# A change to a kernel

A Trainium2 kernel in raw Bass. Each change is traced through the code before it is run; then its result is given, and at the end why.

## The inputs

The reference program's inputs, by name, type and shape:

~~~text
L0_attn_x: float32 [8, 256, 128]
L0_attn_Wq: float32 [128, 1024]
L0_attn_Wk: float32 [128, 1024]
L0_attn_Wv: float32 [128, 256]
L0_attn_Wo: float32 [256, 128]
L0_attn_Wg: float32 [128, 8]
L0_attn_bg: float32 [8]
L0_attn_Wog: float32 [128, 256]
L0_ffn_weight: float32 [128, 128]
L0_ffn_bias: float32 [128]
L1_attn_q_w: float32 [128, 128]
L1_attn_q_b: float32 [128]
L1_attn_k_w: float32 [128, 128]
L1_attn_k_b: float32 [128]
L1_attn_v_w: float32 [128, 128]
L1_attn_v_b: float32 [128]
L1_attn_o_w: float32 [128, 128]
L1_attn_o_b: float32 [128]
L1_ffn_router_w: float32 [128, 16]
L1_ffn_wg_r: float32 [16, 128, 32]
L1_ffn_wu_r: float32 [16, 128, 32]
L1_ffn_wd_r: float32 [16, 32, 128]
L1_ffn_wg_s: float32 [2, 128, 64]
L1_ffn_wu_s: float32 [2, 128, 64]
L1_ffn_wd_s: float32 [2, 64, 128]
~~~

## The kernel

This version passes the check below. Parts that the changes do not touch are left out, as marked.

~~~python
from contextlib import ExitStack
import concourse.bass as bass
from concourse import mybir
ALU = mybir.AluOpType
ACT = mybir.ActivationFunctionType
AX = mybir.AxisListType
# ... lines 7 to 13 stand in the diff
H, DV = 8, 32
GATE_NORM = 16.0
G2 = H * DV // P
HPB = P // DV
NH, HD = 16, 8
QG = 4
HW = 16
NE, ME = 16, 32
NBLK = 5
EPB = P // ME
EPS = 1e-5
FLT_MAX = 3.4028234663852886e38
FP8_MAX = 448.0
STEPS = 4
def lif_thresholds():
# ... lines 29 to 38 left out
    for want in range(1, STEPS + 1):
# ... lines 40 to 46 left out
        steps.append(float(lo))
# ... lines 48 to 52 left out
class Chain:
    def __init__(self, eng, sem, index, per):
        self.eng, self.sem, self.index, self.per, self.k = eng, sem, index, per, 0
    def link(self, ins):
        self.k += 1
        ins.then_inc(self.sem, 1)
    def meet(self):
        self.eng.wait_ge(self.sem, self.index * self.per + self.k)
    def __call__(self, ins, met=None):
        self.link(ins)
        value = self.index * self.per + self.k
        if met is None:
            self.eng.wait_ge(self.sem, value)
        else:
            wait_apart(self.eng, self.sem, value, met)
    def end(self):
        assert self.k == self.per, f"{self.k} links, {self.per} counted on"
def fused_layers(nc, a, out):
    x_dram = a["x"].rearrange("b (c p) d -> b p c d", p=P)
    out_dram = out.rearrange("b (c p) d -> b p c d", p=P)
    with ExitStack() as ctx:
        def sb(name, shape, dt=F32):
            return ctx.enter_context(nc.sbuf_tensor(name, shape, dt))
        def sem(name):
            return ctx.enter_context(nc.semaphore(name))
        wqT = sb("wqT", [P, H, P]); wkT = sb("wkT", [P, H, P])
        wvg = sb("wvg", [P, H * DV + H]); wog = sb("wog", [P, H * DV]); wo = sb("wo", [P, G2, D])
# ... lines 80 to 82 left out
        ffw = sb("ffw", [P, D])
# ... lines 84 to 87 left out
        ident, later, upto = cst[:, 0:P], cst[:, P:2 * P], cst[:, 2 * P:3 * P]
        gmask = cst[:, 3 * P:3 * P + 4]
        signs = cst[:, 3 * P + 4:3 * P + 6]
        head_of = cst[:, 3 * P + 6:3 * P + 6 + H]
        esel = sb("esel", [3 * NE, (NBLK - 1) * P])
        identb = sb("identb", [P, P], BF16)
        shut = sb("shut", [P, P], BF16)
        eselb = sb("eselb", [3 * NE, (NBLK - 1) * P], BF16)
        amat = sb("amat", [P, H, P])
# ... lines 97 to 102 left out
        lp = sb("lp", [P, B * C, P], BF16)
        lpT = sb("lpT", [P, B * C, P], BF16); fromT = sb("fromT", [P, B * C, P], BF16)
# ... lines 105 to 107 left out
        sw = sb("sw", [P, 4]); sx = sb("sx", [P, 4]); scl = sb("scl", [P, 1])
# ... lines 109 to 126 left out
        aT = sb("aT", [P, S])
        arA = sb("arA", [P, C, D]); abn = sb("abn", [P, C, 6]); amv = sb("amv", [P, C, 2]); ars = sb("ars", [P, 2, C])
        crA = sb("crA", [P, 2, C, D]); cbn = sb("cbn", [P, C, 6]); cmv = sb("cmv", [P, C, 2]); crs = sb("crs", [P, 2, C])
        drA = sb("drA", [P, C, D]); dbn = sb("dbn", [P, C, 6]); dmv = sb("dmv", [P, C, 2]); drs = sb("drs", [P, 2, C])
        x3T = sb("x3T", [P, 2, S]); cr = sb("cr", [P, C, D])
        lg = sb("lg", [P, 5, C, NE]); ls = sb("ls", [P, 4, C]); m8 = sb("m8", [P, C, 8]); two8 = sb("two8", [P, C, 8])
        comb = sb("comb", [P, C, NE])
        comb3 = sb("comb3", [P, C, 3, NE], BF16); crest = sb("crest", [P, C, NE])
        cT = sb("cT", [3 * NE, S], BF16); cB = sb("cB", [P, NBLK - 1, S])
        th = sb("th", [P, 2, S]); ha = sb("ha", [P, 2, S]); hb = sb("hb", [P, NBLK, S]); hc = sb("hc", [P, NBLK, S])
        yo = sb("yo", [P, 2, C, D])
        bank = [ctx.enter_context(nc.psum_tensor(f"bank{i}", [P, 512], F32)) for i in range(8)]
        wqk_in = sem("wqk_in"); w_in = sem("w_in"); w2_in = sem("w2_in"); c_in = sem("c_in"); cst_in = sem("cst_in")
# ... lines 140 to 147 stand in the diff
        xT_sb = sem("xT_sb"); g_sb = sem("g_sb"); d_sb = sem("d_sb"); we_sb = sem("we_sb"); og_sb = sem("og_sb")
        st_sb = sem("st_sb"); v_sb = sem("v_sb"); p_sb = sem("p_sb"); oT_sb = sem("oT_sb"); r1_sb = sem("r1_sb")
        cum_ps = sem("cum_ps"); lp_sb = sem("lp_sb"); lp_ps = sem("lp_ps"); to_sb = sem("to_sb"); lpT_sb = sem("lpT_sb"); lpT2_sb = sem("lpT2_sb"); vw_sb = sem("vw_sb")
        mv_sb = sem("mv_sb"); rstd_sb = sem("rstd_sb"); c_oT = sem("c_oT"); c_ln = sem("c_ln"); c_pow = sem("c_pow")
        q8_sb = sem("q8_sb"); q8T_ps = sem("q8T_ps"); q8T_sb = sem("q8T_sb"); f_ps = sem("f_ps"); f_rd = sem("f_rd")
        x2_sb = sem("x2_sb"); x2T_ps = sem("x2T_ps"); x2T_sb = sem("x2T_sb"); qk_ps = sem("qk_ps"); qk_sb = sem("qk_sb")
        vv_ps = sem("vv_ps"); vv_sb = sem("vv_sb"); qk_n = sem("qk_n"); km_sb = sem("km_sb"); va_sb = sem("va_sb"); xo_sb = sem("xo_sb")
        sc_ps = sem("sc_ps"); e_sb = sem("e_sb"); pv_ps = sem("pv_ps"); tr_sb = sem("tr_sb"); aT_sb = sem("aT_sb")
        w_ps = sem("w_ps"); w_rd = sem("w_rd"); x3_sb = sem("x3_sb"); x3T_ps = sem("x3T_ps"); x3T_sb = sem("x3T_sb")
        lg_ps = sem("lg_ps"); lg_rd = sem("lg_rd"); lge = sem("lge"); cmb_sb = sem("cmb_sb"); cT_ps = sem("cT_ps")
        cT_sb = sem("cT_sb"); cB_ps = sem("cB_ps"); cB_sb = sem("cB_sb"); up_ps = sem("up_ps"); th_sb = sem("th_sb")
        hb_sb = sem("hb_sb"); hc_sb = sem("hc_sb"); dn_ps = sem("dn_ps"); dn_rd = sem("dn_rd"); yo_sb = sem("yo_sb")
        out_done = sem("out_done"); yo_free = sem("yo_free")
        amv_sb = sem("amv_sb"); ars_sb = sem("ars_sb"); cmv_sb = sem("cmv_sb"); crs_sb = sem("crs_sb")
        dmv_sb = sem("dmv_sb")
        k_q = sem("k_q"); k_a = sem("k_a"); k_lif = sem("k_lif"); k_n = sem("k_n"); k_c = sem("k_c")
        k_top = sem("k_top"); k_up = sem("k_up"); k_d = sem("k_d")
        c3_sb = sem("c3_sb"); k_c3 = sem("k_c3"); k_pa = sem("k_pa"); k_pc = sem("k_pc"); k_pd = sem("k_pd"); k_fin = sem("k_fin")
# ... lines 166 to 187 left out
        def up_bank(i, k):
            return (7, 0, 1, 2, 3)[k] if alone(i) else (7, 6, 7, 7, 6)[k]
        def spread_bank(i, k):
            return 5 if k == 1 and alone(i - 1) else 6
        def parts(i):
            if isinstance(i, int):
                return tuple(0 <= n < B for n in (i + 1, i, i - 1, i - 2))
            return True, True, True, True
        @block.sync
        def _(sp):
            sp.dma_start(cst[:], a["cst"]).then_inc(cst_in, 16)
            for k in range(2):
                sp.dma_start(xg(k), x_dram[k * B // 2:(k + 1) * B // 2].rearrange("b p c d -> p (b c) d")).then_inc(x0_in[k], 16)
# ... lines 201 to 206 stand in the diff
            def load(b, par, p1, p2):
                if p2:
                    sp.wait_ge(r1_sb, b - 1)
                sp.dma_start(xs[:, par], x_dram[bass.ds(b, 1)].rearrange("a p c d -> p (a c) d")).then_inc(x_in[par], 16)
            batches(sp, load)
            def store(b, par, p1, p2):
                sp.wait_ge(yo_sb, b + 1)
                sp.dma_start(out_dram[bass.ds(b, 1)].rearrange("a p c d -> p (a c) d"), yo[:, par]).then_inc(out_done, 16)
                sp.wait_ge(out_done, b * 16 + 16)
                sp.sem_inc(yo_free, 1)
            sp.sem_inc(yo_free, 2)
            batches(sp, store)
        @block.tensor
        def _(pe):
            pe.wait_ge(cst_in, 16)
            def x_transposes(k):
                pe.wait_ge(x0_in[k // (B // 4)], 16)
                for c in range(2 * C):
# ... lines 225 to 238 stand in the diff
                pe.wait_ge(x0T_sb, k + 1)
                for c in range(2 * C * k, 2 * C * (k + 1)):
# ... lines 241 to 260 stand in the diff
                    for g in range(G2):
                        for j in range(HPB):
                            h = g * HPB + j
                            ins = nc.tensor.matmul(bank[6][DV * j:DV * (j + 1), (c * G2 + g) * P:(c * G2 + g + 1) * P],
                                                   vs[:, par, c, h * DV:(h + 1) * DV], pp[:, c, h, :], start=True, stop=True)
            def across(b, par):
                pe.wait_ge(st_sb, b + 1)
                for g in range(G2):
                    for j in range(HPB):
                        h = g * HPB + j
                        ins = nc.tensor.matmul(bank[7][DV * j:DV * (j + 1), g * P:(g + 1) * P],
                                               st[:, h * DV:(h + 1) * DV], gT[:, par, h, P:S], start=True, stop=True)
                ins.then_inc(o_ps, 1)
            def out_proj(b):
                pe.wait_ge(oT_sb, b + 1)
                for c in range(C):
                    for g in range(G2):
                        ins = nc.tensor.matmul(bank[7][:, (2 + c) * P:(3 + c) * P], oT[:, g, c * P:(c + 1) * P], wo[:, g, :],
                                               start=(g == 0), stop=(g == G2 - 1))
                ins.then_inc(y_ps, 1)
            def attn(b, par, p1, p2):
# ... lines 282 to 287 stand in the diff
                ins.then_inc(v_ps, 1)
                if p1:
                    pe.wait_ge(og_sb, b)
# ... lines 291 to 300 stand in the diff
                        pe.wait_ge(g_sb, b * 4 + r - 1)
                    for k in range(2):
                        ins = nc.tensor.matmul(bank[5 - r % 2][:, k * S:(k + 1) * S], amat[:, 2 * r + k, :], xT[:, par, :],
                                               start=True, stop=True)
                    ins.then_inc(g_ps, 1)
                def decay(c):
                    if p1 or c:
                        pe.wait_ge(d_sb, b * 2 + c)
                    chunk = bass.ds(b * 2 + c, 1)
                    pe.wait_ge(to_sb, b * 2 + c + 1)
                    for k in range(2):
                        nc.tensor.matmul(bank[2 + k][:, :], fromT[:, chunk, :].rearrange("p a s -> p (a s)"),
                                         toT[:, c, 4 * k:4 * k + 4, :], start=True, stop=True)
                        ins = nc.tensor.matmul(bank[2 + k][:, :].rearrange("p (h t) -> p h t", h=4)[:, :, 0:P // 2],
                                               identb[0:P // 2, :], shut[0:P // 2, 0:P // 2].unsqueeze(1).to_broadcast([P // 2, 4, P // 2]),
                                               start=False, stop=True, skip_group_check=True)
                    ins.then_inc(ax_ps, 1)
                def scores(c):
                    if p1 or c:
                        pe.wait_ge(p_sb, b * 2 + c)
                    for k in range(2):
                        ins = nc.tensor.matmul(bank[k][:, :], xT[:, par, c * P:(c + 1) * P],
# ... lines 323 to 335 stand in the diff
                nc.tensor.matmul(bank[7][:, 256:256 + H], fromT[:, bass.ds(b * 2, 1), :].rearrange("p a s -> p (a s)"),
                                 toT[:, 0, :, P - 1], start=True, stop=True)
                for g in range(G2):
                    ins = nc.tensor.matmul(bank[7][:, g * P:(g + 1) * P], headv[:, g * P:(g + 1) * P],
                                           lpT[:, bass.ds(b * 2 + 1, 1), :].rearrange("p a t -> p (a t)"), start=True, stop=True)
                ins.then_inc(we_ps, 1)
# ... lines 342 to 351 stand in the diff
                pe.wait_ge(we_sb, b + 1)
                nc.tensor.matmul(bank[7][:, 0:H * DV], xs[:, par, 0, :], vw[:], start=True, stop=True).then_inc(st_ps, 1)
            batches(pe, attn)
            pe.wait_ge(og_sb, B)
# ... lines 356 to 361 stand in the diff
            def score_half(i, par, g, half_):
                for q in (2 * half_, 2 * half_ + 1):
                    for c in range(C):
                        ins = nc.tensor.matmul(bank[q][:, c * S:(c + 1) * S],
                                               km[32 * q:32 * q + 32, par, g, c * P:(c + 1) * P],
                                               qn[32 * q:32 * q + 32, par, :], start=True, stop=True)
                ins.then_inc(sc_ps, 1)
            def score(i, par, g):
                pe.wait_ge(km_sb, i * QG + g + 1)
                for half_ in range(2):
                    n = i * 8 + 2 * g + half_ - 1
                    if not (isinstance(n, int) and n < 1):
                        pe.wait_ge(e_sb, n)
# ... lines 375 to 390 left out
            def step(i, par):
                ahead, core, behind, experts = parts(i)
                aa, cc, mm = i + 1, i - 1, i - 2
                def up(k):
                    bk = up_bank(i, k)
                    for n in range(2):
                        ins = nc.tensor.matmul(bank[bk][:, n * S:(n + 1) * S], wup[:, k, n, :], x3T[:, par, :], start=True, stop=True)
# ... lines 398 to 407 left out
                if ahead:
# ... lines 409 to 413 left out
                    bt = bank[5][:, 0:P].bitcast(BF16)
                    for c in range(C):
                        ins = nc.tensor.transpose(bt[:, c * P:(c + 1) * P],
                                                  q8[:, bass.ds(aa * 2 + c, 1), :].rearrange("p a d -> p (a d)"), identb[:])
# ... lines 418 to 450 left out
                if experts:
# ... lines 452 to 456 left out
                    for c in range(C):
                        ins = nc.tensor.transpose(ct[0:3 * NE, c * P:(c + 1) * P], comb3[:, c].rearrange("p k e -> p (k e)"), identb[:])
# ... lines 459 to 463 left out
                if ahead:
# ... lines 465 to 467 left out
                    for c in range(C):
                        ins = nc.tensor.transpose(bank[5][:, c * P:(c + 1) * P], arA[:, c, :], ident)
# ... lines 470 to 499 left out
                if behind:
# ... lines 501 to 503 left out
                    for c in range(C):
                        ins = nc.tensor.transpose(bank[5][:, c * P:(c + 1) * P], crA[:, 1 - par, c, :], ident)
# ... lines 506 to 513 left out
                        ins = nc.tensor.matmul(bank[5][:, c * NE:(c + 1) * NE], x3T[:, 1 - par, c * P:(c + 1) * P], wr[:],
                                               start=True, stop=True)
                    ins.then_inc(lg_ps, 1)
                if experts:
                    pe.wait_ge(hb_sb, mm * NBLK + 5)
                    pe.wait_ge(cB_sb, mm * 2 + 2)
                    for c in range(C):
                        for k in range(NBLK):
                            if c == 0 and k:
                                pe.wait_ge(hc_sb, mm * (NBLK - 1) + k)
                            src = hc if k else hb
                            ins = nc.tensor.matmul(bank[6][:, c * P:(c + 1) * P], src[:, k, c * P:(c + 1) * P], wdn[:, k, :],
                                                   start=(k == 0), stop=(k == NBLK - 1))
                    ins.then_inc(dn_ps, 1)
# ... lines 528 to 549 stand in the diff
            nc.scalar.activation(lz[:, 3], lz[:, 0], ACT.Relu, scale=-1.0 / GATE_NORM)
            act.wait_ge(act_one, 1)
# ... lines 552 to 562 stand in the diff
                    act.wait_ge(o_ps, b - 1)
# ... lines 564 to 569 stand in the diff
                def decay(c):
                    act.wait_ge(ax_ps, b * 2 + c + 1)
                    if p1:
                        act.wait_ge(p_sb, b * 2 + c - 1)
                    for k in range(2):
# ... lines 575 to 582 stand in the diff
                    act.wait_ge(oT_sb, b)
                act.wait_ge(we_ps, b + 1)
                nc.scalar.activation(wv[:], bank[7][:, 256:256 + H], ACT.Exp)
                nc.scalar.activation(el[:], bank[7][:, 0:256].rearrange("p (g t) -> p g t", g=G2), ACT.Exp).then_inc(we_sb, 1)
                decay(1)
                act.wait_ge(og_ps, b + 1)
                nc.scalar.activation(ogt[:], bank[6][:, :].rearrange("p (g t) -> p g t", g=G2), ACT.Tanh, scale=0.5)\
                    .then_inc(og_sb, 1)
                act.wait_ge(st_ps, b + 1)
                if p1:
                    act.wait_ge(o_ps, b)
                nc.scalar.activation(st[:], bank[7][:, 0:H * DV], ACT.Copy).then_inc(st_sb, 1)
            batches(act, attn)
            def exps(i, par, g, halves=(0, 1)):
# ... lines 597 to 599 left out
                for h_ in halves:
                    act.wait_ge(sc_ps, i * 8 + 2 * g + h_ + 1)
                    for q in (2 * h_, 2 * h_ + 1):
                        ins = nc.scalar.activation(ee[:, g % 2, q], bank[q][:, :].rearrange("p (c t) -> p c t", c=C),
                                                   ACT.Exp, scale=1.0 / (STEPS * STEPS * float(HD) ** 0.5))
                    ins.then_inc(e_sb, 1)
            def step(i, par):
                ahead, core, behind, experts = parts(i)
                aa, cc, mm = i + 1, i - 1, i - 2
                def tanh(k, bk):
# ... lines 610 to 612 left out
                    nc.scalar.activation(th[:, k % 2], bank[bk][:, 0:S], ACT.Tanh, scale=0.5).then_inc(th_sb, 1)
                def spread(k):
                    act.wait_ge(cB_ps, mm * 2 + k + 1)
                    nc.scalar.activation(cB[:, 2 * k:2 * k + 2], bank[spread_bank(i, k)][:, :].rearrange("p (n t) -> p n t", n=2),
                                         ACT.Copy).then_inc(cB_sb, 1)
# ... lines 618 to 621 left out
                if ahead:
# ... lines 623 to 625 left out
                    nc.scalar.activation(q8T[:], bank[5][:, 0:P].bitcast(BF16), ACT.Copy).then_inc(q8T_sb, 1)
# ... lines 627 to 632 left out
                if experts:
# ... lines 634 to 638 left out
                    nc.scalar.activation(cT[:], bank[6][0:3 * NE, 0:P].bitcast(BF16), ACT.Copy).then_inc(cT_sb, 1)
                    spread(0)
                if ahead:
# ... lines 642 to 644 left out
                    nc.scalar.activation(x2T[:], bank[5][:, 0:S], ACT.Copy).then_inc(x2T_sb, 1)
                if core:
                    exps(i, par, 2)
                if ahead:
# ... lines 649 to 651 left out
                    for n in range(2):
                        ins = nc.scalar.activation(cur[:, n, :], bank[5][:, n * S:(n + 1) * S], ACT.Identity, bias=cols[:, n:n + 1])
# ... lines 654 to 659 left out
                if behind:
                    act.wait_ge(x3T_ps, cc + 1)
                    nc.scalar.activation(x3T[:, 1 - par], bank[5][:, 0:S], ACT.Copy).then_inc(x3T_sb, 1)
                if core:
                    exps(i, par, 3)
                if ahead:
# ... lines 666 to 668 left out
                    for g in range(QG):
                        nc.scalar.activation(km[:, 1 - par, g], kn[:], ACT.Copy, scale=gmask[:, g:g + 1]).then_inc(km_sb, 1)
                if behind:
                    act.wait_ge(k_top, cc * 6 + 2)
                    nc.scalar.activation(lg[:, 2], lg[:, 1], ACT.Exp).then_inc(lge, 1)
            steps(act, step)
        @block.gpsimd
        def _(gp):
            nc.gpsimd.memset(half[:], -0.5).then_inc(half_sb, 1)
            nc.gpsimd.memset(va[:], 0.0).then_inc(half_sb, 1)
            gp.wait_ge(half_sb, 2)
            nc.gpsimd.memset(va[:, :, :, :, HD:HD + 1], float(STEPS)).then_inc(half_sb, 1)
            gp.wait_ge(half_sb, 3)
            def take_xT(b, par, p1, p2):
                if p2:
                    wait_apart(gp, s_ps, b * 2 - 2, (half_sb, 3))
# ... lines 685 to 692 stand in the diff
                nc.gpsimd.tensor_tensor(dst, tmp, half[:, 0:C], ALU.pow).then_inc(done, 1)
            def sums_to(b, c):
                if c == 0:
                    wait_apart(gp, we_ps, b, (to_sb, 2))
                else:
                    wait_apart(gp, ax_ps, b * 2, (to_sb, 2))
                nc.gpsimd.tensor_tensor(toT[32:64, c], lpT[32:64, bass.ds(b * 2 + c, 1), :].rearrange("p a t -> p (a t)")
                                        .unsqueeze(1).to_broadcast([32, H, P]),
                                        head_of[32:64].unsqueeze(2).to_broadcast([32, H, P]), ALU.mult).then_inc(to_sb, 1)
            def norm1(b):
                wait_apart(gp, mv_sb, b + 1, (half_sb, 3))
                ch = Chain(gp, c_pow, b, 1)
                rsqrt(mv[:, :, 1], rstd[:, 0], rstd[:, 1], ch, rstd_sb)
                ch.end()
            def attn(b, par, p1, p2):
                if p1:
                    take_xT(b, par, p1, p2)
                    wait_apart(gp, xT_sb, b + 1, (lpT2_sb, 1))
                    sums_to(b, 0)
                    sums_to(b, 1)
                    wait_apart(gp, to_sb, b * 2 + 2, (lpT2_sb, 1))
                if p1:
                    norm1(b - 1)
                gp.wait_ge(we_sb, b + 1)
                gp.wait_ge(v_sb, b + 1)
                if p1:
                    gp.wait_ge(st_ps, b)
                nc.gpsimd.tensor_tensor(vw[:].rearrange("p (h v) -> p h v", h=H),
                                        vs[:, par, 0, :].rearrange("p (h v) -> p h v", h=H),
# ... lines 722 to 729 stand in the diff
                def weigh(k):
                    gp.wait_ge(hb_sb, mm * NBLK + k + 1)
                    gp.wait_ge(cB_sb, mm * 2 + (k - 1) // 2 + 1)
                    nc.gpsimd.tensor_tensor(hc[:, k], hb[:, k], cB[:, k - 1], ALU.mult).then_inc(hc_sb, 1)
                def parts_of_weights(n):
                    wait_apart(gp, cmb_sb, n + 1, (half_sb, 3))
                    ch = Chain(gp, k_c3, n, 3)
                    ch(nc.gpsimd.tensor_copy(comb3[:, :, 0], comb[:]))
                    ch(nc.gpsimd.tensor_tensor(crest[:], comb[:], comb3[:, :, 0], ALU.subtract), met=(half_sb, 3))
                    ch(nc.gpsimd.tensor_copy(comb3[:, :, 1], crest[:]))
                    nc.gpsimd.tensor_tensor(comb3[:, :, 2], crest[:], comb3[:, :, 1], ALU.subtract).then_inc(c3_sb, 1)
                    ch.end()
                if experts and not alone(i - 1):
                    parts_of_weights(mm)
                if ahead:
                    wait_apart(gp, amv_sb, aa + 1, (half_sb, 3))
                    rsqrt(amv[:, :, 1], ars[:, 0], ars[:, 1], Chain(gp, k_pa, aa, 1), ars_sb)
                if experts and not alone(i):
                    weigh(1)
                if ahead:
                    wait_apart(gp, x2_sb, aa + 1, (half_sb, 3))
                    nc.gpsimd.tensor_tensor(xa[:, bass.ds(aa * 2, 2), :], arA[:], ob_r.unsqueeze(1).to_broadcast([P, C, D]),
                                            ALU.add).then_inc(xo_sb, 1)
                if behind:
                    wait_apart(gp, cmv_sb, cc + 1, (half_sb, 3))
                    rsqrt(cmv[:, :, 1], crs[:, 0], crs[:, 1], Chain(gp, k_pc, cc, 1), crs_sb)
# ... lines 756 to 760 left out
                if experts:
                    wait_apart(gp, dmv_sb, mm + 1, (half_sb, 3))
                    ch = Chain(gp, k_pd, mm, 2)
                    ch(nc.gpsimd.tensor_scalar(drs[:, 0], dmv[:, :, 1], EPS, None, ALU.add))
                    ch(nc.gpsimd.tensor_tensor(drs[:, 1], drs[:, 0], half[:, 0:C], ALU.pow), met=(half_sb, 3))
                    ch.end()
                if experts and not (isinstance(mm, int) and mm == B - 1):
                    wait_apart(gp, yo_free, mm + 1, (half_sb, 3))
                    for c in range(C):
                        ins = nc.gpsimd.tensor_scalar(yo[:, par, c:c + 1, :], drA[:, c:c + 1, :], dmv[:, c, 0:1], drs[:, 1, c:c + 1],
                                                      ALU.subtract, ALU.mult)
                    ins.then_inc(yo_sb, 1)
            steps(gp, step)
        @block.vector
        def _(dve):
            V = nc.vector
            def quantize(ch, src, scale, y, m, dst):
                ch(V.tensor_scalar(y, src, scale, FP8_MAX, ALU.mult, ALU.min))
                ch(V.tensor_scalar(m.bitcast(U32), y.bitcast(U32), 0x7F800000, None, ALU.bitwise_and))
                ch(V.tensor_scalar(m, m, 2.0 ** -6, 1.5 * 2.0 ** 20, ALU.max, ALU.mult))
                ch(V.scalar_tensor_tensor(y, y, -FP8_MAX, m, ALU.max, ALU.add))
                return V.tensor_tensor(dst, y, m, ALU.subtract)
            def scale_of(ch, s):
                ch(V.tensor_scalar(s[:, 0:1], s[:, 1:2], 1e-12, None, ALU.max))
                ch(V.reciprocal(s[:, 1:2], s[:, 0:1]))
                ch(V.tensor_scalar(s[:, 2:3], s[:, 1:2], FP8_MAX, FP8_MAX, ALU.mult, ALU.min))
                ch.link(V.reciprocal(s[:, 3:4], s[:, 2:3]))
            one = Chain(dve, dve_one, 0, 100)
            dve.wait_ge(cst_in, 16)
            one(V.tensor_scalar(shut[:], later, -1e30, None, ALU.mult))
            one(V.memset(headv[:], 0.0))
            V.tensor_copy(headv[0:32].rearrange("p (h v) -> p h v", h=H), head_of[0:32].unsqueeze(2).to_broadcast([32, H, DV]))
            for c in range(C):
                V.tensor_copy(toT[0:P // 2, c], head_of[0:P // 2].unsqueeze(2).to_broadcast([P // 2, H, P]))
            V.tensor_copy(identb[:], ident).then_inc(ident_sb, 1)
            for c in range(C):
                V.tensor_copy(toT[P // 2:P, c], shut[P // 2:P].unsqueeze(1).to_broadcast([P // 2, H, P]))
            V.memset(two8[:], -FLT_MAX)
            one(V.memset(lp[:, :, 0:P // 2], 0.0))
            V.tensor_copy(lp[:, :, P // 2:P], ident[:, P // 2:P].unsqueeze(1).to_broadcast([P, B * C, P // 2]))
            dve.wait_ge(c_in, 32)
# ... lines 802 to 810 stand in the diff
            l32 = bank[7][:, 0:B * C * H].rearrange("p (n h) -> p n h", h=H)
            one(V.tensor_copy(lp[:, :, 0:H], l32))
            one(V.tensor_tensor(cum[:, 0], l32, lp[:, :, 0:H], ALU.subtract))
            one(V.tensor_copy(lp[:, :, H:2 * H], cum[:, 0]))
# ... lines 815 to 830 stand in the diff
                ch(ins, met=(c_in, 32))
                for c in range(C):
                    ins = V.bn_aggr(mvb[:, c, :], bnb[:, c, :])
                ins.then_inc(mv_done, 1)
            def scaled(r, mvb, rs_, rs_ready, index, to):
                dve.wait_ge(rs_ready, index + 1)
                for c in range(C):
                    ins = V.tensor_scalar(to(c), r[:, c:c + 1, :], mvb[:, c, 0:1], rs_[:, 1, c:c + 1], ALU.subtract, ALU.mult)
                return ins
            def ffn_weight():
                dve.wait_ge(wmax_all, 1)
                scale_of(one, sw)
                quantize(one, ffw[:], sw[:, 2:3], wq_t[:, 0], wq_t[:, 1], wfT[:])
                dve.wait_ge(w2_in, 16 * 6)
                V.tensor_copy(eselb[:], esel[:])
                V.tensor_scalar(wdn[:, 0, :], wdn[:, 0, :], 0.5, None, ALU.mult).then_inc(wf_sb, 1)
            def gate_out(b):
# ... lines 848 to 852 left out
                ch.link(V.tensor_tensor(t0[:], bank[7][:, 0:256].rearrange("p (g t) -> p g t", g=G2), el[:], ALU.mult))
                V.scalar_tensor_tensor(oT[:, :, 0:P], ogt[:, :, 0:P], 1.0, intra[:, 0], ALU.add, ALU.mult)
                ch.meet()
                ch(V.tensor_tensor(t1[:], t0[:], intra[:, 1], ALU.add))
                V.scalar_tensor_tensor(oT[:, :, P:S], ogt[:, :, P:S], 1.0, t1[:], ALU.add, ALU.mult).then_inc(oT_sb, 1)
                ch.end()
            def residual(b, par):
                dve.wait_ge(y_ps, b + 1)
                V.tensor_tensor(rs[:], bank[7][:, 256:512].rearrange("p (c d) -> p c d", c=C), xs[:, par], ALU.add)\
# ... lines 862 to 866 left out
            def normal(b, ch):
                ch(scaled(rs, mv, rstd, rstd_sb, b, lambda c: xa[:, bass.ds(b * 2 + c, 1), :]))
                ch.link(V.tensor_reduce(amax[:, bass.ds(b, 1)], xa[:, bass.ds(b * 2, 2), :], AX.XY, ALU.max,
                                        apply_absolute_value=True))
                ch.end()
            def attn(b, par, p1, p2):
                if p1:
                    gate_out(b - 1)
                    ch = residual(b - 1, 1 - par)
                for c in range(C):
                    dve.wait_ge(s_ps, b * 2 + c + 1)
                    dve.wait_ge(d_sb, b * 2 + c + 1)
                    for k in range(2):
                        ins = V.tensor_tensor(pp[:, c, 4 * k:4 * k + 4, :], bank[k][:, :].rearrange("p (h t) -> p h t", h=4),
                                              dd[:, c, 4 * k:4 * k + 4, :], ALU.mult)
# ... lines 882 to 887 stand in the diff
            gate_out(B - 1)
# ... lines 889 to 894 stand in the diff
            thr = lif_thresholds()
            def quant(n, b0, b1):
                y, m = (gT[:, k].rearrange("p h t -> p (h t)")[:, 0:(b1 - b0) * S].rearrange("p (c d) -> p c d", d=D)
                        for k in range(2))
                ch = Chain(dve, k_q, n, 4)
                quantize(ch, xa[:, b0 * C:b1 * C, :], sx[:, 2:3], y, m, q8[:, b0 * C:b1 * C, :]).then_inc(q8_sb, 1)
                ch.end()
            def take_ffn(aa):
                dve.wait_ge(f_ps, aa + 1)
                V.scalar_tensor_tensor(fb[:], bank[5][:, 0:S].rearrange("p (c d) -> p c d", c=C), scl[:, 0:1],
                                       fb_r.unsqueeze(1).to_broadcast([P, C, D]), ALU.mult, ALU.add).then_inc(f_rd, 1)
            def ffn_end(aa):
                if not (isinstance(aa, int) and aa < 1):
# ... lines 908 to 910 left out
            def take_v(aa):
                dve.wait_ge(vv_ps, aa + 1)
                V.tensor_tensor(cur[:, 2, :].rearrange("p (c d) -> p c d", c=C),
                                bank[5][:, 0:S].rearrange("p (c d) -> p c d", c=C),
                                vb_r.unsqueeze(1).to_broadcast([P, C, D]), ALU.add).then_inc(vv_sb, 1)
            def over(n, lo, hi):
# ... lines 917 to 919 left out
                return V.scalar_tensor_tensor(to[:, lo:hi], cur[:, lo:hi], thr[n], before[:, lo:hi], ALU.is_gt, ALU.add)
            def spikes_qk(aa, par):
# ... lines 922 to 925 left out
                V.scalar_tensor_tensor(qn[:, par], cur[:, 0], thr[3], n1[:, 0], ALU.is_gt, ALU.add)
                V.scalar_tensor_tensor(kn[:], cur[:, 1], thr[3], n1[:, 1], ALU.is_gt, ALU.add).then_inc(qk_n, 1)
            def spikes_v(aa, par):
                if not (isinstance(aa, int) and aa < 2):
                    dve.wait_ge(pv_ps, aa * 4 - 4)
                V.scalar_tensor_tensor(va[:, par, :, :, 0:HD], cur[:, 2].rearrange("p (c h d) -> p c h d", c=C, h=NH), thr[3],
                                       n1[:, 2].rearrange("p (c h d) -> p c h d", c=C, h=NH), ALU.is_gt, ALU.add)\
# ... lines 933 to 938 left out
            def attention_sum(cc):
                dve.wait_ge(w_ps, cc + 1)
                dve.wait_ge(xo_sb, cc + 1)
                V.tensor_tensor(cr[:], bank[5][:, 0:S].rearrange("p (c d) -> p c d", c=C), xa[:, bass.ds(cc * 2, 2), :], ALU.add)\
# ... lines 943 to 945 left out
            def per_token(t):
                return t.unsqueeze(2).to_broadcast([P, C, NE])
# ... lines 948 to 962 left out
            def route_pick(cc):
                dve.wait_ge(lge, cc + 1)
                V.tensor_reduce(ls[:, 0], lg[:, 2], AX.X, ALU.add)
                return V.scalar_tensor_tensor(lg[:, 3], lg[:, 4], FLT_MAX, lg[:, 2], ALU.is_ge, ALU.mult)
            def route_sum():
                return V.tensor_reduce(ls[:, 1], lg[:, 3], AX.X, ALU.add)
            def route_norm():
                return V.scalar_tensor_tensor(ls[:, 2], ls[:, 0], 1e-9, ls[:, 1], ALU.mult, ALU.add)
            def route_inverse():
                return V.reciprocal(ls[:, 3], ls[:, 2])
            def route_weights():
                V.scalar_tensor_tensor(comb[:], lg[:, 3], 0.5, per_token(ls[:, 3]), ALU.mult, ALU.mult).then_inc(cmb_sb, 1)
            def gated(cc, k, bk):
                dve.wait_ge(th_sb, cc * NBLK + k + 1)
                V.scalar_tensor_tensor(ha[:, k % 2], th[:, k % 2], 1.0, bank[bk][:, 0:S], ALU.add, ALU.mult)\
                    .then_inc(k_d, 1)
            def hidden(cc, k, bk):
                dve.wait_ge(k_d, cc * NBLK + k + 1)
                V.tensor_tensor(hb[:, k], ha[:, k % 2], bank[bk][:, S:2 * S], ALU.mult).then_inc(hb_sb, 1)
            def weigh(mm, k):
                dve.wait_ge(hb_sb, mm * NBLK + k + 1)
                dve.wait_ge(cB_sb, mm * 2 + (k - 1) // 2 + 1)
                V.tensor_tensor(hc[:, k], hb[:, k], cB[:, k - 1], ALU.mult).then_inc(hc_sb, 1)
            def expert_sum(mm, par):
# ... lines 987 to 989 left out
                V.tensor_tensor(drA[:], bank[6][:, 0:S].rearrange("p (c d) -> p c d", c=C), crA[:, par], ALU.add).then_inc(dn_rd, 1)
# ... lines 991 to 998 left out
            def step(i, par):
# ... lines 1000 to 1014 left out
                if ahead:
                    links = Chain(dve, k_a, aa, 2)
                    dve.wait_ge(f_rd, aa + 1)
                    links.link(V.tensor_tensor(qy[:], fb[:], xa[:, bass.ds(aa * 2, 2), :], ALU.add))
# ... lines 1019 to 1025 left out
                if behind:
                    heads.meet()
                    heads.link(V.tensor_tensor(on[:].rearrange("p b (s j) d -> p s b j d", s=2),
                                               tq[:, :, :, 0:HD].rearrange("p (s b) j d -> p s b j d", s=2),
                                               rd[:].rearrange("p (s b) j -> p s b j", s=2).unsqueeze(4)
                                               .to_broadcast([P, 2, C * 4, 2, HD]), ALU.mult))
# ... lines 1032 to 1149 left out
            one.meet()
            one(V.tensor_tensor(scl[:], sx[:, 3:4], sw[:, 3:4], ALU.mult))
            steps(dve, step)
def kernel(**inputs):
# ... lines 1154 to 1172 left out
    arrays = {
# ... lines 1174 to 1179 left out
        "wqT": heads(w["L0_attn_Wq"]), "wkT": heads(w["L0_attn_Wk"]),
        "wvg": np.concatenate([w["L0_attn_Wv"], w["L0_attn_Wg"]], 1),
        "wog": w["L0_attn_Wog"], "wo": blocks(w["L0_attn_Wo"]),
        "ffw": w["L0_ffn_weight"].T,
# ... lines 1184 to 1196 left out
~~~

## The check

Each version is built for the chip and then run in the instruction-level simulator with its race detector on. The run must end, and the outputs must be finite and agree with the reference within bounds. A version can fail by a data race, a semaphore race, a deadlock, NaN or inf, wrong values, a read of memory that it has not written, or a refusal by the build. The simulator fills memory that was never written with NaN and refuses most reads of bytes that still belong to an earlier tile.

## Change 1, to the kernel above

~~~diff
--- before.py
+++ after.py
@@ -7,7 +7,6 @@
 F32 = mybir.dt.float32
 BF16 = mybir.dt.bfloat16
 U32 = mybir.dt.uint32
-RMAX = bass.bass_isa.ReduceOp.max
 P = 128
 B, S, D = 8, 256, 128
 C = S // P
@@ -140,8 +139,8 @@
         x0_in = [sem("x0_in_first"), sem("x0_in_second")]; x0T_ps = sem("x0T_ps"); x0T_sb = sem("x0T_sb"); z_ps = sem("z_ps"); z_sb = sem("z_sb")
         am_ps = sem("am_ps"); am_sb = sem("am_sb"); gate = sem("gate"); la_sb = sem("la_sb"); ident_sb = sem("ident_sb")
         half_sb = sem("half_sb")
-        wmax = sem("wmax"); wmax_all = sem("wmax_all"); wf_sb = sem("wf_sb")
-        xmax = sem("xmax"); xmax_all = sem("xmax_all"); dve_one = sem("dve_one"); act_one = sem("act_one")
+        wmax = sem("wmax"); wmax_ps = sem("wmax_ps"); wmax_all = sem("wmax_all"); wf_sb = sem("wf_sb")
+        xmax = sem("xmax"); xmax_ps = sem("xmax_ps"); xmax_all = sem("xmax_all"); dve_one = sem("dve_one"); act_one = sem("act_one")
         x_in = [sem("x_in_even"), sem("x_in_odd")]
         v_ps = sem("v_ps"); g_ps = sem("g_ps"); ax_ps = sem("ax_ps"); we_ps = sem("we_ps")
         og_ps = sem("og_ps"); s_ps = sem("s_ps"); st_ps = sem("st_ps"); o_ps = sem("o_ps"); y_ps = sem("y_ps")
@@ -201,6 +200,10 @@
                 if k == 0:
                     sp.dma_start(wvg[:], a["wvg"]).then_inc(c_in, 16)
             sp.dma_start(rows[:], a["rows"]).then_inc(c_in, 16)
+            for dst, name in ((wqT, "wqT"), (wkT, "wkT")):
+                sp.dma_start(dst[:], a[name]).then_inc(wqk_in, 16)
+            for dst, name in ((wog, "wog"), (wo, "wo"), (ffw, "ffw")):
+                sp.dma_start(dst[:], a[name]).then_inc(w_in, 16)
             sp.dma_start(esel[:], a["esel"]).then_inc(w2_in, 16)
             for dst, name in ((wqkvo, "wqkvo"), (cols, "cols"), (wr, "wr"), (wup, "wup"), (wdn, "wdn")):
                 sp.dma_start(dst[:], a[name]).then_inc(w2_in, 16)
@@ -225,14 +228,7 @@
                     ins = nc.tensor.transpose(bank[k][:, c * P:(c + 1) * P],
                                               xg(k // (B // 4))[:, k % (B // 4) * 2 * C + c, :], ident)
                 ins.then_inc(x0T_ps, 1)
-            for k in range(B // 4):
-                x_transposes(k)
-            pe.wait_ge(wqk_in, 32)
-            for h in range(H):
-                ins = nc.tensor.matmul(bank[5 + h // 4][:, (h % 4) * P:(h % 4 + 1) * P], wqT[:, h, :], wkT[:, h, :],
-                                       start=True, stop=True)
-            ins.then_inc(am_ps, 1)
-            for k in range(B // 4, B // 2):
+            for k in range(B // 2):
                 x_transposes(k)
             pe.wait_ge(c_in, 32)
             for k in range(B // 2):
@@ -241,20 +237,25 @@
                     ins = nc.tensor.matmul(bank[7][:, c * H:(c + 1) * H], xTa[:, c // C, c % C * P:(c % C + 1) * P],
                                            wvg[:, H * DV:], start=True, stop=True)
             ins.then_inc(z_ps, 1)
-            pe.wait_ge(w_in, 16 * 3)
+            pe.wait_ge(wqk_in, 32)
+            for h in range(H):
+                ins = nc.tensor.matmul(bank[5 + h // 4][:, (h % 4) * P:(h % 4 + 1) * P], wqT[:, h, :], wkT[:, h, :],
+                                       start=True, stop=True)
+            ins.then_inc(am_ps, 1)
             def running_sums():
                 pe.wait_ge(la_sb, 1)
                 nc.tensor.matmul(bank[7][:, 0:B * C * H], upto, la[:].rearrange("p n h -> p (n h)"), start=True, stop=True)\
                     .then_inc(cum_ps, 1)
-            def sums_by_row():
+            def across_partitions(col, bk, ready, done):
+                pe.wait_ge(ready, 1)
+                nc.tensor.transpose(bank[bk][:, 0:P], col.to_broadcast([P, P]), ident).then_inc(done, 1)
+            def sums_by_row(k, bk):
                 pe.wait_ge(ident_sb, 1)
                 pe.wait_ge(lp_sb, 1)
-                for k in range(2):
-                    bt = bank[k][:, :].bitcast(BF16)
-                    for n in range(B):
-                        ins = nc.tensor.transpose(bt[:, n * P:(n + 1) * P], lp[:, k * B + n, :], identb[:])
-                    ins.then_inc(lp_ps, 1)
-                pe.wait_ge(lpT_sb, 2)
+                bt = bank[bk][:, :].bitcast(BF16)
+                for n in range(B):
+                    ins = nc.tensor.transpose(bt[:, n * P:(n + 1) * P], lp[:, k * B + n, :], identb[:])
+                ins.then_inc(lp_ps, 1)
             def inside(b, par):
                 pe.wait_ge(p_sb, b * 2 + 2)
                 for c in range(C):
@@ -282,6 +283,8 @@
                 pe.wait_ge(xT_sb, b + 1)
                 if p1:
                     pe.wait_ge(g_sb, b * 4)
+                if p1 and not p2:
+                    pe.wait_ge(wmax_all, 1)
                 for c in range(C):
                     ins = nc.tensor.matmul(bank[4][:, c * H * DV:(c + 1) * H * DV], xT[:, par, c * P:(c + 1) * P],
                                            wvg[:, 0:H * DV], start=True, stop=True)
@@ -291,10 +294,11 @@
                     inside(b - 1, 1 - par)
                     across(b - 1, 1 - par)
                 if not p1:
+                    running_sums()
                     pe.wait_ge(am_sb, 1)
                 for r in range(4):
                     if not p1 and r == 2:
-                        running_sums()
+                        sums_by_row(0, 0)
                     if r == 1:
                         pe.wait_ge(v_sb, b + 1)
                     if r >= 2:
@@ -323,13 +327,12 @@
                                                gT[:, par, 4 * k:4 * k + 4, c * P:(c + 1) * P], start=True, stop=True)
                     ins.then_inc(s_ps, 1)
                 if not p1:
-                    sums_by_row()
+                    sums_by_row(1, 6)
+                    pe.wait_ge(lpT_sb, 2)
                 decay(0)
                 if p1:
                     out_proj(b - 1)
                 pe.wait_ge(g_sb, b * 4 + 4)
-                if not p1:
-                    pe.wait_ge(lpT2_sb, 1)
                 scores(0)
                 if p1:
                     pe.wait_ge(r1_sb, b)
@@ -342,10 +345,15 @@
                 decay(1)
                 if p1:
                     pe.wait_ge(oT_sb, b)
+                else:
+                    pe.wait_ge(lpT2_sb, 1)
+                    pe.wait_ge(w_in, 16 * 3)
                 for g in range(G2):
                     ins = nc.tensor.matmul(bank[6][:, g * S:(g + 1) * S], wog[:, g * P:(g + 1) * P], xT[:, par, :],
                                            start=True, stop=True)
                 ins.then_inc(og_ps, 1)
+                if not p1:
+                    across_partitions(sw[:, 0:1], 4, wmax, wmax_ps)
                 scores(1)
                 pe.wait_ge(vw_sb, b + 1)
                 pe.wait_ge(x_in[par], loads(b, par))
@@ -356,6 +364,7 @@
             inside(B - 1, (B - 1) % 2)
             across(B - 1, (B - 1) % 2)
             out_proj(B - 1)
+            across_partitions(sx[:, 0:1], 0, xmax, xmax_ps)
             pe.wait_ge(wf_sb, 1)
             pe.wait_ge(w2_in, 16 * 6)
             pe.wait_ge(r1_sb, B)
@@ -528,22 +537,11 @@
             steps(pe, step)
         @block.scalar
         def _(act):
-            for dst, name in ((wqT, "wqT"), (wkT, "wkT")):
-                act.dma_start(dst[:], a[name]).then_inc(wqk_in, 16)
-            for dst, name in ((wog, "wog"), (wo, "wo"), (ffw, "ffw")):
-                act.dma_start(dst[:], a[name]).then_inc(w_in, 16)
             def take_xTa(k):
                 act.wait_ge(x0T_ps, k + 1)
                 nc.scalar.activation(xTa[:, 2 * k:2 * k + 2, :], bank[k][:, :].rearrange("p (b t) -> p b t", b=2), ACT.Copy)\
                     .then_inc(x0T_sb, 1)
-            for k in range(B // 4):
-                take_xTa(k)
-            act.wait_ge(am_ps, 1)
-            for k in range(2):
-                ins = nc.scalar.activation(amat[:, 4 * k:4 * k + 4, :], bank[5 + k][:, :].rearrange("p (h d) -> p h d", h=4),
-                                           ACT.Copy, scale=float(P) ** -0.5)
-            ins.then_inc(am_sb, 1)
-            for k in range(B // 4, B // 2):
+            for k in range(B // 2):
                 take_xTa(k)
             act.wait_ge(z_sb, 1)
             nc.scalar.activation(lz[:, 1], lz[:, 0], ACT.Abs, scale=1.0 / GATE_NORM).then_inc(act_one, 1)
@@ -552,11 +550,15 @@
             nc.scalar.activation(lz[:, 2], lz[:, 1], ACT.Exp, scale=-1.0).then_inc(act_one, 1)
             act.wait_ge(act_one, 2)
             nc.scalar.activation(lz[:, 1], lz[:, 2], ACT.Ln, bias=1.0).then_inc(gate, 1)
+            act.wait_ge(am_ps, 1)
+            for k in range(2):
+                ins = nc.scalar.activation(amat[:, 4 * k:4 * k + 4, :], bank[5 + k][:, :].rearrange("p (h d) -> p h d", h=4),
+                                           ACT.Copy, scale=float(P) ** -0.5)
+            ins.then_inc(am_sb, 1)
             def sums_by_row():
                 act.wait_ge(lp_ps, 1)
                 bt = bank[0][:, :].bitcast(BF16).rearrange("p (n t) -> p n t", n=B)
                 nc.scalar.activation(lpT[:, 0:B, :], bt, ACT.Copy).then_inc(lpT_sb, 1)
-                nc.scalar.activation(fromT[:, 0:B, :], bt, ACT.Identity, scale=signs[:, 0:1], bias=signs[:, 1:2]).then_inc(lpT_sb, 1)
             def attn(b, par, p1, p2):
                 act.wait_ge(v_ps, b + 1)
                 if p2:
@@ -564,6 +566,8 @@
                     act.wait_ge(vw_sb, b - 1)
                 nc.scalar.activation(vs[:, par], bank[4][:, :].rearrange("p (c n) -> p c n", c=C), ACT.Copy).then_inc(v_sb, 1)
                 for r in range(4):
+                    if not p1 and r == 2:
+                        sums_by_row()
                     act.wait_ge(g_ps, b * 4 + r + 1)
                     nc.scalar.activation(gT[:, par, 2 * r:2 * r + 2, :],
                                          bank[5 - r % 2][:, :].rearrange("p (h t) -> p h t", h=2), ACT.Copy).then_inc(g_sb, 1)
@@ -575,8 +579,6 @@
                         ins = nc.scalar.activation(dd[:, c, 4 * k:4 * k + 4, :],
                                                    bank[2 + k][:, :].rearrange("p (h t) -> p h t", h=4), ACT.Exp)
                     ins.then_inc(d_sb, 1)
-                if not p1:
-                    sums_by_row()
                 decay(0)
                 if p1:
                     act.wait_ge(vw_sb, b)
@@ -685,8 +687,6 @@
                 nc.gpsimd.tensor_copy(xT[:, par, :], xTa[:, bass.ds(b, 1), :].rearrange("p a t -> p (a t)")).then_inc(xT_sb, 1)
             gp.wait_ge(x0T_sb, 1)
             take_xT(0, 0, False, False)
-            gp.wait_ge(wmax, 1)
-            nc.gpsimd.partition_all_reduce(sw[:, 1:2], sw[:, 0:1], P, RMAX).then_inc(wmax_all, 1)
             gp.wait_ge(la_sb, 1)
             def rsqrt(var, tmp, dst, chain, done):
                 chain(nc.gpsimd.tensor_scalar(tmp, var, EPS, None, ALU.add))
@@ -722,8 +722,6 @@
                                         wv[:].unsqueeze(2).to_broadcast([P, H, DV]), ALU.mult).then_inc(vw_sb, 1)
             batches(gp, attn)
             norm1(B - 1)
-            gp.wait_ge(xmax, 1)
-            nc.gpsimd.partition_all_reduce(sx[:, 1:2], sx[:, 0:1], P, RMAX).then_inc(xmax_all, 1)
             def step(i, par):
                 ahead, core, behind, experts = parts(i)
                 aa, cc, mm = i + 1, i - 1, i - 2
@@ -802,9 +800,6 @@
             dve.wait_ge(z_ps, 1)
             V.tensor_tensor(lz[:, 0], bank[7][:, 0:B * C * H].rearrange("p (n h) -> p n h", h=H),
                             bg_r.unsqueeze(1).to_broadcast([P, B * C, H]), ALU.add).then_inc(z_sb, 1)
-            dve.wait_ge(w_in, 16 * 3)
-            one(V.tensor_scalar(wo[:], wo[:], 0.5, None, ALU.mult))
-            V.tensor_reduce(sw[:, 0:1], ffw[:], AX.X, ALU.max, apply_absolute_value=True).then_inc(wmax, 1)
             dve.wait_ge(gate, 1)
             V.scalar_tensor_tensor(la[:], lz[:, 3], -1.0, lz[:, 1], ALU.mult, ALU.subtract).then_inc(la_sb, 1)
             dve.wait_ge(cum_ps, 1)
@@ -815,16 +810,23 @@
             one(V.tensor_tensor(cum[:, 1], cum[:, 0], lp[:, :, H:2 * H], ALU.subtract))
             one(V.tensor_copy(lp[:, :, 2 * H:3 * H], cum[:, 1]))
             V.tensor_copy(lp[:, :, 32:32 + 3 * H], lp[:, :, 0:3 * H]).then_inc(lp_sb, 1)
+            dve.wait_ge(w_in, 16 * 3)
+            V.tensor_reduce(sw[:, 0:1], ffw[:], AX.X, ALU.max, apply_absolute_value=True).then_inc(wmax, 1)
+            one(V.tensor_scalar(wo[:], wo[:], 0.5, None, ALU.mult))
             def first_sums_to(c):
                 V.tensor_tensor(toT[32:64, c], lpT[32:64, c, :].unsqueeze(1).to_broadcast([32, H, P]),
                                 head_of[32:64].unsqueeze(2).to_broadcast([32, H, P]), ALU.mult).then_inc(to_sb, 1)
-            dve.wait_ge(lpT_sb, 1)
+            def rows_of_sums(bk):
+                return bank[bk][:, :].bitcast(BF16).rearrange("p (n t) -> p n t", n=B)
+            dve.wait_ge(lp_ps, 1)
+            V.tensor_scalar(fromT[:, 0:B, :], rows_of_sums(0), signs[:, 0:1], signs[:, 1:2], ALU.mult, ALU.add).then_inc(lpT_sb, 1)
+            dve.wait_ge(lpT_sb, 2)
             first_sums_to(0)
+            first_sums_to(1)
             dve.wait_ge(lp_ps, 2)
-            bt = bank[1][:, :].bitcast(BF16).rearrange("p (n t) -> p n t", n=B)
-            V.tensor_copy(lpT[:, B:2 * B, :], bt)
-            V.tensor_scalar(fromT[:, B:2 * B, :], bt, signs[:, 0:1], signs[:, 1:2], ALU.mult, ALU.add).then_inc(lpT2_sb, 1)
-            first_sums_to(1)
+            V.tensor_copy(lpT[:, B:2 * B, :], rows_of_sums(6))
+            V.tensor_scalar(fromT[:, B:2 * B, :], rows_of_sums(6), signs[:, 0:1], signs[:, 1:2], ALU.mult, ALU.add)\
+                .then_inc(lpT2_sb, 1)
             def stats(ch, r, bnb, mvb, mv_done):
                 for c in range(C):
                     ins = V.bn_stats(bnb[:, c, :], r[:, c, :])
@@ -882,6 +884,9 @@
                     ins.then_inc(p_sb, 1)
                     if p1 and c == 0:
                         normal(b - 1, ch)
+                    elif c == 0:
+                        dve.wait_ge(wmax_ps, 1)
+                        V.tensor_reduce(sw[:, 1:2], bank[4][:, 0:P], AX.X, ALU.max).then_inc(wmax_all, 1)
                 if not p1:
                     ffn_weight()
             batches(dve, attn)
@@ -889,6 +894,8 @@
             normal(B - 1, residual(B - 1, (B - 1) % 2))
             dve.wait_ge(c_ln, B * 3)
             V.tensor_reduce(sx[:, 0:1], amax[:, 0:B], AX.X, ALU.max).then_inc(xmax, 1)
+            dve.wait_ge(xmax_ps, 1)
+            V.tensor_reduce(sx[:, 1:2], bank[0][:, 0:P], AX.X, ALU.max).then_inc(xmax_all, 1)
             dve.wait_ge(xmax_all, 1)
             scale_of(one, sx)
             dve.wait_ge(half_sb, 3)
~~~

### Trace

1. The hunks, in order.
 - `RMAX` goes; `wmax_ps` and `xmax_ps` are new semaphores.
 - Sync queue: the loads of wqT, wkT, wog, wo and ffw move here from the scalar queue.
 - Tensor prologue: all `x_transposes` run first, then z in bank 7, then the amat product in banks 5 and 6.
 - `across_partitions` is new; `sums_by_row` takes a bank (0, then 6).
 - Tensor attn: `wmax_all` wait at batch 1; earlier `running_sums`; moved waits on lpT_sb, lpT2_sb and w_in; a transpose of sw into bank 4; after the batches, one of sx into bank 0.
 - Scalar: amat copy after the gate; `sums_by_row` writes only lpT, at r == 2.
 - GpSimd: both `partition_all_reduce` calls go.
 - Vector: ffw maximum and wo scaling move down; fromT for chunks 0 to 7 is made here; bank 6 is read for chunks 8 to 15; maxima come from banks 4 and 0.

2. Are the moved loads still waited for? wqk_in still reaches 32 before the amat product. w_in reaches 48 before Vector reads ffw and wo, and before the tensor engine reads wog (`pe.wait_ge(w_in, 16 * 3)` in the first batch). `out_proj` reads wo after oT_sb, which Vector raises after scaling wo in its own order. All are whole counts on one semaphore, so no partial completion is used.

3. Prologue banks. Transposes fill banks 0 to 3, and the z loop waits for x0T_sb 1 to 4. z lies in bank 7; Vector reads it before z_sb, which leads to gate, la_sb and then `running_sums`, so bank 7 is free for the sums. amat lies in 5 and 6; Scalar reads it and raises am_sb, awaited before g with r = 0 (bank 5). Bank 4 takes v first. Closed.

4. Could the first batch deadlock? The tensor engine issues v, waits la_sb, then am_sb. Scalar issues gate before waiting am_ps, and the amat product precedes v. Vector makes la, waits cum_ps, writes lp. At r == 2 the tensor engine waits lp_sb, transposes into bank 0, then issues g. Scalar waits lp_ps at r == 2, before g_ps 3; the tensor order matches. Vector raises lpT_sb, then to_sb twice, then waits lp_ps 2, which the tensor engine raises before its own wait for lpT_sb 2. No cycle appears.

5. Semaphore lpT_sb now has one increment from Scalar and one from Vector. Both waits are for 2, the total, so neither can be met by the wrong single increment. to_sb gets Vector's two, then GpSimd's after `wait_apart(..., (to_sb, 2))`.

6. Bank 6 for the second half: the amat read was closed by am_sb. Vector's copy and tensor_scalar read it in turn, and lpT2_sb follows the second. The tensor engine waits lpT2_sb 1 before writing og into bank 6. Only Vector reads in that span. GpSimd's later reads of lpT rows follow `(lpT2_sb, 1)`. Closed.

7. Bank 4 for sw. Batch 0: r = 3 fills bank 4, Scalar drains it for g_sb 4, and the tensor engine waits `b * 4 + 4` = 4 before scores(0). The transpose comes after that and after `wmax`. Vector reduces 128 columns after wmax_ps, writing sw[:, 1:2]. In batch 1 v waits wmax_all 1. `scale_of` overwrites sw[:, 0:1] only after wmax_ps, so the tensor read is finished. Each output row of the transpose holds all 128 partition maxima, so the X maximum equals the old all-reduce. Vector does this between p_sb 1 and its c = 1 wait on s_ps 2; scores(1) needs only p_sb 1, so this does not block.

8. Bank 0 for sx. `inside(7)` waited p_sb 16, so Vector's last read of bank 0 is over. `xmax` depends on y_ps from `out_proj(7)`, issued earlier. Vector reduces after xmax_ps. Later printed bank 0 writers depend on quantized data that Vector makes after that reduction. sx[:, 0:1] is rewritten after the tensor read. Closed.

9. Operands: Vector reads PSUM through one tensor input with signs as pointer scalars in SBUF, the form the second half already had; the maxima go to SBUF. The zero-step column is an SBUF input of a transpose along the free dimension; partitions come from dim 0. Nothing here is refused by a stated rule.

10. Bank 0 for the first half has two readers. Scalar: `act.wait_ge(lp_ps, 1)` then `nc.scalar.activation(lpT[:, 0:B, :], bt, ACT.Copy)`, with bt over bank[0]. Vector: `dve.wait_ge(lp_ps, 1)` then `V.tensor_scalar(fromT[:, 0:B, :], rows_of_sums(0), ...)`. Does anything order the two? Each raises lpT_sb on finishing, and Vector's `dve.wait_ge(lpT_sb, 2)` comes after its own read. Scalar waits on nothing from Vector's bank 0 read before its own read. Both start on the same increment, over all 128 partitions and the whole bank.

11. Does a pair of reads matter? The Trainium skill's page "PSUM — Partial Sum Buffer" states that ScalarE and VectorE on the same bank and quadrant at once raise PSUM_COLLISION, reads against reads included, and that the readers then mostly get wrong data. The old code kept them apart: Scalar read bank 0 twice, Vector read bank 1. The writers around bank 0 are ordered (scores(0) follows lpT_sb 2), so this read pair is the only unordered one.

12. Weighing. Waits, counts, values and the other banks close. The bank 0 read pair has no order on any schedule, and both engines are released by one increment; it would show as a PSUM bank conflict. What remains open is whether the check flags two reads, since no byte is altered; if it does not, nothing else printed stands in the way. The forecast is a bank conflict in bank 0, held with moderate confidence.

Verdict before the run: it fails with a data race (chance of passing: 44 in 100).

### Result

The version failed with a data race.

~~~text
PsumBankConflict: PSUM bank conflict (core 0): Activation READ(bank0) and the earlier DVE READ(bank0) both use PSUM bank 0, partitions 0-31, and nothing orders them: the earlier instruction is DVE instruction #22 and engine Activation is only synchronized with DVE instructions through #19.
Prior Instruction I-2913 : DVE TensorScalarPtr wait:S[lp_ps]>=1 out=[dt.bfloat16@fromT_set:[[2048, 128], [1, 1024]]] in=[dt.bfloat16@bank0_set:[[1024, 128], [1, 1024]], dt.float32@cst_set+388:[[398, 128], [1, 1]], dt.float32@cst_set+389:[[398, 128], [1, 1]]] op0=AluOpType.mult reverse0=False op1=AluOpType.add reverse1=False apply_transpose=False is_tensor_scalar_addr=False is_scalar_tensor_tensor=False is_tensor_tensor_scan=False negate_second_output=False  update:S[lpT_sb]++1
Current Instruction I-1703 : ACT Activation wait:S[lp_ps]>=1 out=[dt.bfloat16@lpT_set:[[2048, 128], [1, 1024]]] in=[dt.bfloat16@bank0_set:[[1024, 128], [1, 1024]], 0, 1, 0] func=ActivationFunctionType.Copy  update:S[lpT_sb]++1
~~~

## Trying a fix

Steps 10 and 11 found this: DVE TensorScalarPtr I-2913 and Activation I-1703 both read bank 0 on `lp_ps>=1`. A repair can order the reads: Scalar's existing `lpT_sb` increment can release Vector, whose own increment comes later.

~~~diff
--- before.py
+++ after.py
@@ -819,5 +819,5 @@
             def rows_of_sums(bk):
                 return bank[bk][:, :].bitcast(BF16).rearrange("p (n t) -> p n t", n=B)
-            dve.wait_ge(lp_ps, 1)
+            dve.wait_ge(lpT_sb, 1)
             V.tensor_scalar(fromT[:, 0:B, :], rows_of_sums(0), signs[:, 0:1], signs[:, 1:2], ALU.mult, ALU.add).then_inc(lpT_sb, 1)
             dve.wait_ge(lpT_sb, 2)
~~~

Only Scalar can supply the first `lpT_sb` increment, because Vector's own follows the wait, so the bank 0 reads become ordered. Scalar's wait on `lp_ps` carries the order after the transposes. Scalar reaches its copy without needing Vector's later work, so no cycle appears. The totals of 2 remain. The remaining risk is a second fault hidden behind this one, in the transposes of the maxima or in a left-out line. Chance of passing: 86 in 100.

The patched version passed the check.

The run confirms that the wait on `lpT_sb` orders the two reads and that no second fault shows in the check; the patched version was not run on a chip. The patch cures the fault and gives up only the overlap of the two reads of bank 0. Making Scalar's copy wait for Vector's increment instead is another place to mend, which no run tested.

## Why change 1 failed

The rule that decides the case is on the Trainium skill's page "PSUM — Partial Sum Buffer": two engines on one bank and quadrant collide, reads against reads included. Before the change Scalar made both `lpT[:, 0:B]` and `fromT[:, 0:B]` from bank 0, while Vector read bank 1. By that page a chip would be harmed too where the two reads overlap in time, with status 1004 and mostly wrong data for the readers. A chip was not run.

The trace in hindsight. Steps 10 and 11 decided it, and they hold. The result settles the doubt in step 12, "whether the check flags two reads": it does.

Step 5 says of `lpT_sb` that "Both waits are for 2, the total", which holds for the failing version. The patched version adds a wait for 1. It is safe because Vector's own increment is ordered after that wait, so Scalar's is the one counted.

Step 8 leans on quantized data for "Later printed bank 0 writers", and some of the tensor lines between are left out.

To carry over. When two of TensorE, ScalarE and VectorE use one PSUM bank in the same 32-partition quadrant, check that the two accesses are ordered even if both only read: a shared wait on the producer orders neither against the other.
